# A change to a kernel

A Trainium2 kernel in raw Bass. Each change is traced through the code before it is run; then its result is given, and at the end why.

## The inputs

From the reference program:

~~~python
kernel_name = 'mk_conv_attn_hybrid_d4_conv_nhwc384_r4_16881e'
~~~

The reference program's inputs, by name, type and shape:

~~~text
x: float32 [16, 16, 16, 96]
L0_conv_ln1_w: float32 [96]
L0_conv_ln1_b: float32 [96]
L0_conv_qkv_w: float32 [96, 288]
L0_conv_qkv_b: float32 [288]
L0_conv_proj_w: float32 [96, 96]
L0_conv_proj_b: float32 [96]
L0_conv_rpb_table: float32 [225, 12]
L0_conv_ln2_w: float32 [96]
L0_conv_ln2_b: float32 [96]
L0_conv_mlp_w1: float32 [96, 384]
L0_conv_mlp_b1: float32 [384]
L0_conv_mlp_w2: float32 [384, 96]
L0_conv_mlp_b2: float32 [96]
L1_conv_n1_g: float32 [96]
L1_conv_n1_b: float32 [96]
L1_conv_w_in: float32 [96, 192]
L1_conv_b_in: float32 [192]
L1_conv_k_conv: float32 [3, 3, 1, 192]
L1_conv_on_g: float32 [192]
L1_conv_on_b: float32 [192]
L1_conv_w_out: float32 [192, 96]
L1_conv_b_out: float32 [96]
L1_conv_n2_g: float32 [96]
L1_conv_n2_b: float32 [96]
L1_conv_w1: float32 [96, 384]
L1_conv_b1: float32 [384]
L1_conv_w2: float32 [384, 96]
L1_conv_b2: float32 [96]
L2_attn_Wqkv: float32 [96, 1152]
L2_attn_Wproj: float32 [384, 96]
L2_attn_bproj: float32 [96]
L2_ffn_W1: float32 [384, 96]
L2_ffn_b1: float32 [384]
L2_ffn_W2: float32 [96, 384]
L2_ffn_b2: float32 [96]
L3_attn_Wk: float32 [96, 96]
L3_attn_Wq: float32 [96, 96]
L3_attn_Wv: float32 [96, 96]
L3_attn_Wp: float32 [96, 96]
L3_attn_bp: float32 [96]
L3_ffn_gate_w: float32 [96, 4]
L3_ffn_gate_b: float32 [4]
L3_ffn_w1: float32 [4, 96, 384]
L3_ffn_b1: float32 [4, 384]
L3_ffn_w2: float32 [4, 384, 96]
L3_ffn_b2: float32 [4, 96]
~~~

## The kernel

This version passes the check below. Parts that the changes do not touch are left out, as marked.

~~~python
from contextlib import ExitStack
import numpy as np
import concourse.bass as bass
from concourse import mybir
F32 = mybir.dt.float32
BF16 = mybir.dt.bfloat16
ALU = mybir.AluOpType
ACT = mybir.ActivationFunctionType
AX = mybir.AxisListType
P = 128
IMAGES = 16
SIDE = 16
TOK = SIDE * SIDE
C = 96
TILES = IMAGES * TOK // P
HID = 4 * C
KH = HID // P
LN_EPS = 1e-5
WS = 8
WTOK = WS * WS
# ... lines 21 to 29 left out
GIMG = IMAGES // GROUPS
GT = 2 * GIMG
EXPERTS = 4
EPS_Q = 1e-5
QB = 128.0
def after(eng, sem, count):
    if not isinstance(count, int) or count > 0:
        eng.wait_ge(sem, count)
def alone(eng, k):
    eng.wait_ge(k.started, 1)
def pairs(eng, steps, body):
    for s in range(2):
        body(s, s, s == 0)
    with eng.Fori(1, steps // 2) as g:
        for s in range(2):
            body(g * 2 + s, s, False)
class Core:
# ... lines 47 to 50 left out
    def sb(self, name, shape, dt=F32, ctx=None):
        return (ctx or self.ctx).enter_context(self.nc.sbuf_tensor(name, shape, dt))
    def sems(self, prefix, names):
        self.sem[prefix] = {n: self.nc.alloc_semaphore(name=f"{prefix}_{n}") for n in names.split()}
# ... lines 55 to 63 left out
def pipeline(eng, steps, body):
    for q in range(2):
        body(q, q, q == 0, False)
    with eng.Fori(1, steps // 2 - 1) as g:
        for q in range(2):
            body(g * 2 + q, q, False, False)
    for q in range(2):
        body(steps - 2 + q, q, False, q == 1)
def in_turn(steps, body):
    for n in range(steps):
        body(n, n % 2, n == 0, n == steps - 1)
def keep_warm(pe, k, out, times=1):
    n = out.shape[-1] // P
    for _ in range(times):
        pe.matmul(out.rearrange("p (a c) -> p a c", c=P), k.identb[:], k.causal[:, None, :].broadcast_to([P, n, P]),
                  start=True, stop=True, skip_group_check=True)
def halves(pe, out, weights, moving, **flags):
    for i in range(2):
        columns = slice(64 * i, 64 * i + 64)
        last = pe.matmul(out[columns], weights[:, columns], moving, **flags)
    return last
def exists(n, steps):
    return not isinstance(n, int) or 0 <= n < steps
def tiles_of(t, first, count):
    return t[:, bass.ds(first, count), :]
def normalise(pool, k, s, n, count, y, bias, free, tiles=None):
    if tiles is None and isinstance(n, int) and n == 0:
        for i, name in enumerate(("var", "centred", "rstd", "y") + (() if bias is None else ("xb",))):
            pool.memset(k.flags[:, i:i + 1], 0.0).then_inc(s[name], 1)
        return
    tiles = n * count if tiles is None else tiles
# ... lines 95 to 99 left out
    after(pool, s["T"], free)
# ... lines 101 to 108 left out
    if bias is not None:
        pool.tensor_tensor(x, x, bias[:, None, :].broadcast_to([P, count, C]), ALU.add).then_inc(s["xb"], 1)
def next_first_step(pool, k, s, steps):
    count, bias = k.next_norm
    pool.wait_ge(s["mv"], 4)
    normalise(pool, k, s, steps, count, k.Y[0][:, 0:count, :], bias, steps, 0)
# ... lines 115 to 122 left out
        last = dve.bn_stats(k.stats[:, t, :], k.X[:, bass.ds(n * count + t, 1), :])
# ... lines 124 to 131 left out
    for t in range(count):
        last = dve.bn_aggr(k.aggr[:, t, :], k.stats[:, t, :])
    last.then_inc(s["ag"], 1)
    dve.wait_ge(s["ag"], n + 1)
    dve.tensor_copy(tiles_of(k.MV, n * count, count), k.aggr[:, 0:count, :]).then_inc(s["mv"], 1)
def add_and_stats(dve, k, s, n, count, new):
    add_new(dve, k, s, n, count, new)
    statistics(dve, k, s, n, count)
# ... lines 140 to 146 stand in the diff
    sb = k.sb
    k.X = sb("X", [P, TILES, C])
    k.MV = sb("MV", [P, TILES, 2])
    k.ident = sb("ident", [P, P])
    k.identb = sb("identb", [P, P], BF16)
    k.causal = sb("causal", [P, P], BF16)
    k.eps = sb("eps", [P, 8, 1])
    k.minus_half = sb("minus_half", [P, 8, 1])
# ... lines 155 to 160 left out
    k.hT = [sb(f"hT{i}", [C, 512]) for i in range(2)]
    loads, table_loads = [], []
    def weight(name, shape, src, dst=None):
        t = sb(name, shape)
        loads.append((t[:] if dst is None else dst(t), src))
        return t
    def column(name, src):
        return weight(name, [src.shape[0], 1], src[:, None])
    def row(name, src):
        return weight(name, [P, src.shape[0]], src[None, :].broadcast_to([P, src.shape[0]]))
    k.g1, k.b1 = column("w_g1", a["L0_conv_ln1_w"]), column("w_b1", a["L0_conv_ln1_b"])
    k.wqkv0 = weight("w_qkv0", [P, 3 * C], a["L0_conv_qkv_w"], lambda t: t[0:C, :])
# ... lines 173 to 176 left out
    k.wp0 = weight("w_p0", [C, C], a["L0_conv_proj_w"])
    bp0 = row("w_bp0", a["L0_conv_proj_b"])
    k.bp0 = sb("bp0", [P, C])
    k.headmask = weight("headmask", [C, H0 // 3], a["headmask"])
# ... lines 181 to 184 left out
    for wx in range(2):
        for qy in range(WS):
            src = bass.AP(tensor=table.tensor, offset=qy * span * H0, ap=[[H0, WS], [span * H0, WS], [1, WS * H0]])
            p0 = wx * WTOK + qy * WS
            table_loads.append((bias0r[p0:p0 + WS].rearrange("q (y x) h -> q y (x h)", y=WS), src))
    def mlp(p, g, b, w1, b1, w2, b2):
        return dict(g=column(p + "g", g), b=column(p + "b", b), w1=weight(p + "w1", [C, HID], w1),
                    b1=weight(p + "b1", [P, KH], b1.rearrange("(k p) -> p k", p=P)),
                    w2=weight(p + "w2", [P, KH, C], w2.rearrange("(k p) c -> p k c", p=P)), b2=row(p + "b2", b2))
    stage = weight("causal_f", [P, P], a["causal"])
    loads.append((k.ident[:], a["ident"]))
    k.late = []
    first, loads = loads, k.late
    k.mlp0 = mlp("m0", a["L0_conv_ln2_w"], a["L0_conv_ln2_b"], a["L0_conv_mlp_w1"], a["L0_conv_mlp_b1"],
                 a["L0_conv_mlp_w2"], a["L0_conv_mlp_b2"])
    k.g3, k.b3 = column("w_g3", a["L1_conv_n1_g"]), column("w_b3", a["L1_conv_n1_b"])
    k.win = sb("w_in", [C, 2 * P])
    loads.append((k.win[:, 0:CI], a["L1_conv_w_in"]))
    loads.append((k.win[:, CI:2 * P], a["L1_conv_w_in"][:, P:CI]))
    k.bin, k.ong, k.onb = sb("b_in", [P, 2]), sb("on_g", [P, 2]), sb("on_b", [P, 2])
    k.kconv, k.wout = sb("k_conv", [P, 2, 9]), sb("w_out", [P, 2, C])
    k.stack2 = weight("stack2", [P, CI - P], a["stack2"])
    for j, p0, channels in ((0, 0, slice(0, P)), (1, 0, slice(P, CI)), (1, CI - P, slice(P, CI))):
        rows = slice(p0, p0 + channels.stop - channels.start)
        for t, name in ((k.bin, "b_in"), (k.ong, "on_g"), (k.onb, "on_b")):
            loads.append((t[rows, j:j + 1], a["L1_conv_" + name][channels, None]))
        loads.append((k.kconv[rows, j, :], a["L1_conv_k_conv"].rearrange("a b o p -> p (a b o)")[channels]))
        loads.append((k.wout[rows, j, :], a["L1_conv_w_out"][channels]))
    k.bout = row("b_out", a["L1_conv_b_out"])
    k.mixer = weight("mixer", [P, 2, TOK], a["mixer"].rearrange("(j p) t -> p j t", p=P))
# ... lines 215 to 218 left out
    for part, t in enumerate((k.wq2, k.wk2)):
        for p in range(PAIRS2):
            base = part * H2 * D2 + p * 2 * D2
            loads.append((t[:, p, :, 0:D2], a["L2_attn_Wqkv"][:, base:base + 2 * D2].rearrange("c (h d) -> c h d", h=2)))
    k.wv2 = weight("w_v2", [C, H2 * D2], a["L2_attn_Wqkv"][:, 2 * H2 * D2:3 * H2 * D2])
    k.wp2 = sb("w_p2", [P, PAIRS2, C])
    for h in range(2):
        for i in range(2):
            loads.append((k.wp2[64 * h + 32 * i:64 * h + 32 * i + D2 // 2, :, :],
                          a["L2_attn_Wproj"].rearrange("(p h i d) c -> h i d p c", h=2, i=2, d=D2 // 2)[h, i]))
    k.ones2 = weight("ones2", [P, 1], a["ones2"])
    k.bp2 = row("w_bp2", a["L2_attn_bproj"])
    k.fb1 = weight("f_b1", [P, KH], a["L2_ffn_b1"].rearrange("(k p) -> p k", p=P))
    k.fb2 = row("f_b2", a["L2_ffn_b2"])
    k.wqv3, k.wk3 = sb("w_qv3", [C, H3, 2 * D3]), sb("w_k3", [C, H3, 2 * D3])
    loads.append((k.wqv3[:, :, 0:D3], a["L3_attn_Wq"].rearrange("c (g d) -> c g d", d=D3)))
    loads.append((k.wqv3[:, :, D3:2 * D3], a["L3_attn_Wv"].rearrange("c (g d) -> c g d", d=D3)))
    loads.append((k.wk3[:, :, 0:D3], a["L3_attn_Wk"].rearrange("c (g d) -> c g d", d=D3)))
    k.wp3 = sb("w_p3", [P, H3, C])
    for j in range(4):
        loads.append((k.wp3[32 * j + D3:32 * j + 2 * D3, :, :], a["L3_attn_Wp"].rearrange("(g d) c -> d g c", d=D3)))
    k.rows3 = weight("rows3", [P, 3], a["rows3"])
    k.causalt = weight("causal_t", [P, P], a["causalt"])
# ... lines 242 to 248 stand in the diff
    k.lower = weight("lower", [P, EXPERTS, EXPERTS], a["lower"][None, :, :].broadcast_to([P, EXPERTS, EXPERTS]))
    k.g76, k.g19 = HID // GROUPS, C // GROUPS
    k.less1, k.less2 = sb("f_less1", [k.g76, GROUPS, C]), sb("f_less2", [k.g19, GROUPS, HID])
    k.part = sb("f_part", [P, 2, GROUPS])
    k.mean = sb("f_mean", [P, 2, GROUPS])
    k.f1 = weight("f_w1", [k.g76, GROUPS, C], a["L2_ffn_W1"][0:GROUPS * k.g76, :].rearrange("(g o) c -> o g c", g=GROUPS))
    k.f2 = weight("f_w2", [k.g19, GROUPS, HID], a["L2_ffn_W2"][0:GROUPS * k.g19, :].rearrange("(g o) c -> o g c", g=GROUPS))
    def x_load(eng, image):
        src = a["x"].rearrange("b (y i) w d -> (i w) (b y) d", i=WS)
        eng.dma_start(k.X[:, 2 * image:2 * image + 2, :], src[:, 2 * image:2 * image + 2, :]).then_inc(s[f"x{image // 4}"], 16)
    def sync(sp):
        for image in (0, 2) + tuple(range(4, IMAGES)):
            x_load(sp, image)
        sp.wait_ge(s["ones"], 1)
    def gpsimd(pool):
        pool.memset(k.eps[:], LN_EPS).then_inc(k.started, 1)
        pool.memset(k.minus_half[:], -0.5)
        for t in (k.wq2, k.wk2, k.wp2, k.wk3, k.wp3, k.part, k.ones):
            last = pool.memset(t[:], 1.0 if t is k.ones else 0.0)
        last.then_inc(s["ones"], 1)
        pool.wait_ge(s["w"], 16 * len(first))
# ... lines 270 to 275 left out
        pool.tensor_copy(k.bias0[:].rearrange("p h k -> p k h"), bias0r[:, ::-1, :]).then_inc(s["bias"], 1)
        yield
    def tensor(pe):
        pe.wait_ge(s["w"], 16 * len(first))
# ... lines 280 to 282 left out
    def scalar(act):
        for image in (1, 3):
            x_load(act, image)
        for dst, src in first:
# ... lines 287 to 289 left out
        act.wait_ge(s["w"], 16 * len(first))
# ... lines 291 to 304 left out
        last = dve.bn_stats(k.stats[:, 6 + t, :], k.X[:, 2 * i + t, None, :])
# ... lines 306 to 308 left out
        last = dve.bn_aggr(k.MV[:, 2 * i + t, :], k.stats[:, 6 + t, :])
    last.then_inc(s["mv"], 1)
def window_attention(k, bank, begin):
    nc = k.nc
    s = k.sems("wa", LN_SEMS + "late init pad bq T hT qk q kx vp v sc add mx sub exp pt pte av rec a oT oTe pj")
    with ExitStack() as ctx:
        def sb(name, shape, dt=F32):
            return k.sb("wa_" + name, shape, dt, ctx)
# ... lines 317 to 324 left out
        S = [sb(f"s{i}", [P, H0, WTOK]) for i in range(4)]
# ... lines 326 to 329 left out
        AT = sb("at", [C, TOK])
        scale = float(D0) ** -0.5
        with nc.Block() as block:
            @block.sync
            def _(sp):
                begin.sync(sp)
                for dst, src in k.late:
                    sp.dma_start(dst, src, allow_slow_non_contiguous=True).then_inc(s["late"], 16)
                sp.wait_ge(s["late"], 16 * len(k.late))
# ... lines 339 to 361 left out
            def _(pe):
                def tokens_t(n):
                    pe.wait_ge(s["y"], n + 1)
                    after(pe, s["hT"], n)
# ... lines 366 to 369 left out
                    last.then_inc(s["T"], 1)
                def queries_keys(n):
                    pe.wait_ge(s["hT"], n + 1)
# ... lines 373 to 381 left out
                def scores(u):
# ... lines 383 to 388 left out
                    for w in range(2):
                        o = (2 * t + w) * WTOK
                        for g in range(3):
                            rows = slice(32 * g, 32 * g + 32)
                            last = pe.matmul(bank[3 + g][w * WTOK:(w + 1) * WTOK, 0:G4 * WTOK], qT[n % 2][rows, o:o + WTOK],
                                             kx[n % 2][rows, :, o:o + WTOK], start=True, stop=True)
                    last.then_inc(s["sc"], 1)
                def probs_t(u, b):
                    pe.wait_ge(s["exp"], u + 1)
# ... lines 398 to 416 left out
                def outputs_t(n):
                    pe.wait_ge(s["a"], 2 * n + 2)
                    pe.wait_ge(s["hT"], min(n + 5, IMAGES))
                    for t in range(2):
                        rows = bank[0][0:C, t * P:(t + 1) * P].rearrange("p (i v c) -> p v i c", i=WS, v=2)
                        last = pe.transpose(rows, A[n % 2][:, t, :], k.ident[:])
# ... lines 423 to 458 left out
            def _(act):
# ... lines 460 to 464 left out
                def exps(u):
                    act.wait_ge(s["sub"], u + 1)
                    act.activation(S[u % 4][:], S[u % 4][:], ACT.Exp).then_inc(s["exp"], 1)
# ... lines 468 to 471 left out
                def tokens(n):
                    act.wait_ge(s["T"], n + 1)
                    after(act, s["vp"], n - 1)
                    act.activation(h2[n % 2][0:C], bank[0][0:C, 0:TOK].rearrange("p (v k) -> p v k", v=4)[:, :, None, :].broadcast_to([C, 4, 2, WTOK]),
                                   ACT.Identity, bias=k.b1[:], scale=k.g1[:]).then_inc(s["hT"], 1)
                def queries(n):
                    act.wait_ge(s["kx"], n + 1)
                    after(act, s["sc"], 2 * n - 2)
                    act.activation(qT[n % 2][:], bank[1][0:C, 0:TOK], ACT.Identity, bias=bqs[:], scale=scale).then_inc(s["q"], 1)
                def values(n):
                    act.wait_ge(s["vp"], n + 1)
                    after(act, s["av"], 2 * n - 6)
                    for half in range(2):
                        rows = slice(half * WTOK, (half + 1) * WTOK)
# ... lines 486 to 508 left out
            def _(dve):
# ... lines 510 to 533 left out
                def biased_scores(u):
                    x = S[u % 4]
                    dve.wait_ge(s["sc"], u + 1)
                    if u == 0:
                        dve.wait_ge(k.sem["set"]["bias"], 1)
# ... lines 539 to 569 left out
def mlp(k, bank, prefix, w):
    nc = k.nc
    s = k.sems(prefix, LN_SEMS + "T hT up gelu down")
    steps = TILES // 4
    with ExitStack() as ctx:
        G = [k.sb(f"{prefix}_G{i}", [P, KH, 512], F32, ctx) for i in range(2)]
        with nc.Block() as block:
# ... lines 577 to 584 left out
            def _(pe):
                def down(n, slot):
                    pe.wait_ge(s["gelu"], KH * (n + 1))
                    after(pe, s["x"], n)
                    for t in range(4):
                        for j in range(KH):
                            last = halves(pe, bank[7][:, t * C:(t + 1) * C], G[slot][:, j, t * P:(t + 1) * P], w["w2"][:, j, :],
                                          start=(j == 0), stop=(j == KH - 1))
                    last.then_inc(s["down"], 1)
                def body(n, slot, first):
# ... lines 595 to 598 left out
                    last.then_inc(s["T"], 1)
                    if not first:
                        down(n - 1, 1 - slot)
                    pe.wait_ge(s["hT"], n + 1)
                    after(pe, s["gelu"], KH * (n - 1))
                    for j in range(KH):
                        halves(pe, bank[3 * slot + j], w["w1"][:, j * P:(j + 1) * P], k.hT[slot][:], start=True, stop=True).then_inc(s["up"], 1)
# ... lines 606 to 608 left out
            def _(act):
                def body(n, slot, first):
                    after(act, s["down"], n - 1)
                    for j in range(KH):
                        act.wait_ge(s["up"], KH * n + j + 1)
                        act.activation(G[slot][:, j, :], bank[3 * slot + j][:], ACT.Gelu, bias=w["b1"][:, j:j + 1]).then_inc(s["gelu"], 1)
                pairs(act, steps, body)
            @block.vector
            def _(dve):
                def residual(n):
                    dve.wait_ge(s["down"], n + 1)
# ... lines 620 to 622 left out
                def body(n, slot, first):
                    dve.wait_ge(s["T"], n + 1)
                    after(dve, s["up"], KH * (n - 1))
                    dve.tensor_scalar(k.hT[slot][:], bank[6][0:C, :], w["g"][:], w["b"][:], ALU.mult, ALU.add).then_inc(s["hT"], 1)
# ... lines 627 to 630 left out
def conv_mixer(k, bank):
    nc = k.nc
    s = k.sems("cm", LN_SEMS + "z T hT in p taps acc1 conv ct loc mix bn2 ag2 va2 rs2 of2 z2 zT zTe out diag init")
    with ExitStack() as ctx:
        def sb(name, shape, dt=F32):
            return k.sb("cm_" + name, shape, dt, ctx)
        NARROW = CI - P
        part = (P, NARROW)
        grid = [sb(f"g{i}", [P, 2, GRID, GRID]) for i in range(2)]
        acc = [sb(f"acc{i}", [P, TOK]) for i in range(2)]
# ... lines 641 to 648 left out
        with nc.Block() as block:
# ... lines 650 to 685 left out
            def _(pe):
# ... lines 687 to 709 left out
                def tokens(n, slot):
                    pe.wait_ge(s["y"], n + 1)
                    after(pe, s["hT"], n)
                    for t in range(2):
                        last = pe.transpose(bank[0][0:C, t * P:(t + 1) * P], k.Y[slot][:, t, :], k.ident[:])
                    last.then_inc(s["T"], 1)
                def widen(n, slot):
                    pe.wait_ge(s["hT"], n + 1)
# ... lines 718 to 759 left out
            def _(act):
# ... lines 761 to 769 left out
                def tokens(n, slot):
                    act.wait_ge(s["T"], n + 1)
                    after(act, s["in"], n - 1)
                    act.activation(k.hT[slot][:, 0:TOK], bank[0][0:C, 0:TOK], ACT.Identity, bias=k.b3[:], scale=k.g3[:]).then_inc(s["hT"], 1)
# ... lines 774 to 858 left out
def full_attention(k, bank):
    nc = k.nc
    s = k.sems("fa", LN_SEMS + "sum total mean centre less sign init pad T hT pj e sc nm zt aug st exp av otr rec nrm ote out")
    with ExitStack() as ctx:
        def sb(name, shape, dt=F32):
            return k.sb("fa_" + name, shape, dt, ctx)
# ... lines 865 to 878 left out
        with nc.Block() as block:
# ... lines 880 to 895 left out
            def _(pe):
                def scores(v):
# ... lines 898 to 901 left out
                    for c in range(2):
                        for i in range(2):
                            rows = slice(64 * i, 64 * i + 64)
                            last = pe.matmul(bank[b + i][:, c * TOK:(c + 1) * TOK], A[n % 2][rows, p, c * P:(c + 1) * P],
                                             B[n % 2][rows, p, :], start=True, stop=True)
# ... lines 907 to 912 left out
                def shifted(v):
                    n, p, b = v // PAIRS2, v % PAIRS2, 2 * (v % 2)
                    pe.wait_ge(s["aug"], v + 1)
                    for c in range(2):
                        for i in range(2):
                            rows = slice(64 * i, 64 * i + 64)
                            last = pe.matmul(bank[b + i][:, c * TOK:(c + 1) * TOK], B[n % 2][rows, p, c * P:(c + 1) * P],
                                             A[n % 2][rows, p, :], start=True, stop=True)
                    last.then_inc(s["st"], 1)
                def values(v):
                    n, p = v // PAIRS2, v % PAIRS2
                    pe.wait_ge(s["exp"], v + 1)
# ... lines 925 to 927 left out
                    for c in range(2):
                        for i in range(2):
                            last = pe.matmul(bank[4 + v % 2][64 * i:64 * i + 64, 0:TOK], V[n % 2][:, c, 2 * p + i, :], E[v % 2][:, i, c, :],
                                             start=(c == 0), stop=(c == 1), skip_group_check=True)
                    last.then_inc(s["av"], 1)
                def out(n):
                    pe.wait_ge(s["ote"], PAIRS2 * (n + 1))
                    pe.wait_ge(s["hT"], min(n + 3, IMAGES))
# ... lines 936 to 940 left out
                def tokens(m):
                    pe.wait_ge(s["y"], m + 1)
                    after(pe, s["e"], 6 * m - 1)
                    for t in range(2):
                        last = pe.transpose(bank[6][0:C, t * P:(t + 1) * P], k.Y[m % 2][:, t, :], k.ident[:])
                    last.then_inc(s["T"], 1)
                def project(m, j, b):
                    if j == 0:
                        pe.wait_ge(s["hT"], m + 1)
                    if j < 4:
                        for i in range(2):
                            w = (k.wq2 if j < 2 else k.wk2)[:, 2 * (j % 2) + i, :, :].rearrange("c h d -> c (h d)")
                            last = pe.matmul(bank[b][:, i * TOK:(i + 1) * TOK], w, k.hT[m % 2][:, 0:TOK], start=True, stop=True)
                    else:
                        last = pe.matmul(bank[b][:, 0:H2 * D2], k.hT[m % 2][:, (j - 4) * P:(j - 3) * P], k.wv2[:], start=True, stop=True)
                    last.then_inc(s["pj"], 1)
                def work(v):
                    n, p = v // PAIRS2, v % PAIRS2
                    m, fetch = n + 1, n + 1 < IMAGES
                    if p == 0:
                        if fetch:
                            tokens(m)
# ... lines 963 to 981 left out
                tokens(0)
# ... lines 983 to 995 left out
            def _(act):
                def exps(v):
                    b = 2 * (v % 2)
                    act.wait_ge(s["st"], v + 1)
                    after(act, s["av"], v - 1)
                    act.activation(E[v % 2][:], k.banks[:, b:b + 2, :].rearrange("p i (c q) -> p i c q", c=2), ACT.Exp).then_inc(s["exp"], 1)
                def tokens(m):
                    act.wait_ge(s["T"], m + 1)
                    after(act, s["pj"], 6 * (m - 1))
                    act.activation(k.hT[m % 2][:, 0:TOK], bank[6][0:C, 0:TOK], ACT.Copy).then_inc(s["hT"], 1)
                def project(m, j, b):
                    act.wait_ge(s["pj"], 6 * m + j + 1)
                    pair = slice(2 * (j % 2), 2 * (j % 2) + 2)
                    if j == 0:
                        after(act, s["st"], PAIRS2 * (m - 1))
                    if j < 2:
                        act.activation(A[m % 2][:, pair, :], bank[b][:].rearrange("p (a b) -> p a b", a=2), ACT.Copy, scale=scale).then_inc(s["e"], 1)
                    elif j < 4:
                        act.activation(B[m % 2][:, pair, :], bank[b][:].rearrange("p (a b) -> p a b", a=2), ACT.Identity, bias=k.ones2[:]).then_inc(s["e"], 1)
# ... lines 1015 to 1020 left out
                tokens(0)
                for j in range(5):
                    project(0, j, (7, 0, 1, 2, 6)[j])
                for v in range(UNITS + 1):
# ... lines 1025 to 1028 left out
                    if p == 0:
                        if fetch:
                            tokens(m)
# ... lines 1032 to 1042 left out
            def _(dve):
# ... lines 1044 to 1085 left out
                for v in range(UNITS + 2):
# ... lines 1087 to 1089 left out
                    if v in (1, 2):
                        rows, w = ((k.g76, k.f1), (k.g19, k.f2))[v - 1]
                        dve.tensor_reduce(k.part[0:rows, v - 1, :], w[:], AX.X, ALU.add).then_inc(s["sum"], 1)
# ... lines 1093 to 1098 left out
                    if p == 2 and n >= 1:
                        statistics(dve, k, s, n - 1, 2)
                    if UNITS - 5 <= v < UNITS:
                        signs(v - UNITS + 5)
                statistics(dve, k, s, IMAGES - 1, 2)
def binary_ffn(k, bank, ctx, nxt):
    s = k.sem["bf"]
    def sb(name, shape, dt=F32):
        return k.sb("bf_" + name, shape, dt, ctx)
# ... lines 1108 to 1114 stand in the diff
    def scales(dve, i, g, src, done):
        dve.wait_ge(s[src], g + 1)
        dve.tensor_scalar(cc[:, i, 3:4], ar[:, i:i + 1], EPS_Q, None, ALU.add).then_inc(s[f"top{i}"], 1)
        dve.wait_ge(s[f"top{i}"], g + 1)
        dve.reciprocal(cc[:, i, 0:1], cc[:, i, 3:4]).then_inc(s[f"inv{i}"], 1)
        dve.tensor_scalar(cc[:, i, 1:2], cc[:, i, 3:4], (QB - EPS_Q) / QB, None, ALU.mult)
        dve.tensor_scalar(cc[:, i, 2:3], cc[:, i, 3:4], -(QB - EPS_Q) / QB, None, ALU.mult)
        dve.wait_ge(s[f"inv{i}"], g + 1)
        dve.tensor_scalar(cc[:, i, 0:1], cc[:, i, 0:1], QB, None, ALU.mult).then_inc(s[done], 1)
    def gpsimd(pool):
# ... lines 1125 to 1129 left out
        for g in range(GROUPS):
            normalise(pool, k, s, g, GT, k.Y[g % 2][:, 0:GT, :], None, g - 1)
        for _ in run:
            pass
    def tensor(pe):
        def up(g):
            pe.wait_ge(s["hT"], g + 1)
            for j in range(KH):
                for i in range(2):
                    u = 2 * j + i
                    after(pe, s["h"], 6 * g + u - 3)
                    halves(pe, bank[2 + u % 4][:, 0:half], w1T[:, j * P:(j + 1) * P], hT[:, i * half:(i + 1) * half], start=True, stop=True).then_inc(s["up"], 1)
        def down(g):
            pe.wait_ge(s["gelu"], KH * (g + 1))
            after(pe, s["z"], 2 * g)
            after(pe, s["ar2"], g)
            for t in range(GT):
                for j in range(KH):
                    last = halves(pe, bank[6 + t // 3][:, (t % 3) * C:(t % 3 + 1) * C], H[g % 2][:, j, t * P:(t + 1) * P], w2T[:, j, :],
                                  start=(j == 0), stop=(j == KH - 1))
            last.then_inc(s["down"], 1)
        def tokens(g):
            pe.wait_ge(s["y"], g + 1)
            after(pe, s["hT"], g)
            for t in range(GT):
                last = pe.transpose(bank[t // 3][0:C, (t % 3) * P:(t % 3 + 1) * P], k.Y[g % 2][:, t, :], k.ident[:])
            last.then_inc(s["T"], 1)
        def spread(i, b):
            return halves(pe, bank[b][:, half:half + P], am[:, i:i + 1].broadcast_to([P, P]), k.ident[:], start=True, stop=True)
        for g in range(GROUPS):
            last = pe.transpose(bank[1][0:C, g * k.g76:(g + 1) * k.g76], k.f1[:, g, :], k.ident[0:k.g76, 0:k.g76])
            for j in range(KH):
# ... lines 1162 to 1164 left out
        tokens(0)
        run = nxt.tensor(pe)
        for g in range(GROUPS + 1):
            if g < GROUPS:
                up(g)
            if g + 1 < GROUPS:
                tokens(g + 1)
            if g >= 1:
                down(g - 1)
# ... lines 1174 to 1188 left out
    def scalar(act):
        def tokens(g):
            act.wait_ge(s["T"], g + 1)
            after(act, s["up"], 6 * g)
            for i in range(2):
                last = act.activation(hT[:, i * half:(i + 1) * half], bank[i][0:C, 0:half], ACT.Copy)
            last.then_inc(s["hT"], 1)
        tokens(0)
        run = nxt.scalar(act)
        for g in range(GROUPS):
            after(act, s["down"], g - 1)
            for j in range(KH):
                for i in range(2):
                    u = 2 * j + i
                    act.wait_ge(s["up"], 6 * g + u + 1)
                    act.activation(H[g % 2][:, j, i * half:(i + 1) * half], bank[2 + u % 4][:, 0:half], ACT.Identity, bias=k.fb1[:, j:j + 1]).then_inc(s["h"], 1)
            if g + 1 < GROUPS:
                tokens(g + 1)
            else:
                next(run)
            for j in range(KH):
                act.wait_ge(s["clip"], KH * g + j + 1)
                act.activation(H[g % 2][:, j, :], H[g % 2][:, j, :], ACT.Gelu, scale=cc[:, 0, 0:1]).then_inc(s["gelu"], 1)
        for _ in run:
            pass
    def vector(dve):
# ... lines 1215 to 1219 left out
        dve.tensor_copy(w2T[:, :, 0:GROUPS * k.g19], bank[2][:, 0:KH * P].rearrange("p (j c) -> p j c", j=KH)[:, :, 0:GROUPS * k.g19]).then_inc(s["twe"], 1)
        def hidden_max(g):
            dve.wait_ge(s["h"], 6 * (g + 1))
            after(dve, s["bc1"], g)
            dve.tensor_reduce(am[:, 0:1], H[g % 2][:], AX.XY, ALU.max, apply_absolute_value=True).then_inc(s["am"], 1)
        def hidden_clip(g):
            dve.wait_ge(s["bc1"], g + 1)
            after(dve, s["gelu"], KH * g)
# ... lines 1228 to 1230 left out
            for j in range(KH):
                dve.tensor_scalar(H[g % 2][:, j, :], H[g % 2][:, j, :], cc[:, 0, 1:2], cc[:, 0, 2:3], ALU.min, ALU.max).then_inc(s["clip"], 1)
        def output(g):
            dve.wait_ge(s["down"], g + 1)
# ... lines 1235 to 1241 left out
        def quantised_output(g):
# ... lines 1243 to 1249 left out
            x = tiles_of(k.X, g * GT, GT)
            dve.scalar_tensor_tensor(out=x, in0=Z[:], scalar=cc[:, 1, 0:1], in1=x, op0=ALU.mult, op1=ALU.add).then_inc(s["x"], 1)
            statistics(dve, k, s, g, GT)
# ... lines 1253 to 1266 left out
def causal_attention(k, bank, ctx, nxt):
# ... lines 1268 to 1274 left out
    def sb(name, shape, dt=F32):
        return k.sb("ca_" + name, shape, dt, ctx)
# ... lines 1277 to 1289 left out
    def strip(j, n=2 * D3):
        return slice(32 * j, 32 * j + n)
    def cols(h, lo, hi):
        return slice(h * TOK + lo * P, h * TOK + hi * P)
    def gpsimd(pool):
# ... lines 1295 to 1304 left out
        pool.wait_ge(prev["T"], GROUPS)
        for m in range(NG):
            pool.wait_ge(prev["mv"], min(-(-8 * (m + 1) // GT), GROUPS))
# ... lines 1308 to 1310 left out
    def tensor(pe):
        def scores(u, p, c):
            n, h = u // UN, u % UN // 2
            for jj in range(2):
                j = 2 * p + jj
                pe.matmul(bank[j][:, c * P:(2 * c + 1) * P], A[n % 2][strip(j, D3), cols(h, c, c + 1)],
                          B[n % 2][strip(j, D3), cols(h, 0, c + 1)], start=(c == 0), stop=False, skip_group_check=True)
# ... lines 1318 to 1328 left out
        def products(u):
# ... lines 1330 to 1346 left out
            if old:
                if u == 1:
                    pe.wait_ge(s["cmask"], 1)
                masked(1 - p, causalT).then_inc(s["st"], 1)
# ... lines 1351 to 1355 left out
        def values(step):
            n, h = step // H3, step % H3
            pe.wait_ge(s["exp"], 2 * step + 2)
# ... lines 1359 to 1368 left out
        def tokens(m, i):
            if i == 0:
                pe.wait_ge(s["y"], m + 1)
                after(pe, s["abe"], 6 * m)
                after(pe, s["v"], 3 * m)
            elif m == 1:
                pe.wait_ge(prev["z"], 2 * GROUPS)
            for t in range(4):
                last = pe.transpose(bank[(5 if m else 0) + i][0:C, t * P:(t + 1) * P], k.Y[m % 2][:, 4 * i + t, :], k.ident[:])
            last.then_inc(s["T"], 1)
        def project(m, q, b, i):
            if q == 0 and i == 0:
                pe.wait_ge(s["hT"], 2 * m + 2)
# ... lines 1382 to 1392 left out
        def out(n, i):
            if i == 0:
                if n == NG - 1:
                    pe.wait_ge(k.sem["ex"]["gate"], 1)
# ... lines 1397 to 1456 left out
        for i in range(2):
            tokens(0, i)
# ... lines 1459 to 1490 left out
    def scalar(act):
        def exps(u):
            act.wait_ge(s["st"], u + 1)
            after(act, s["av"], u // 2 - 1)
            p = u % 2
            act.activation(E[u // 2 % 2][:, 2 * p:2 * p + 2, :], k.banks[:, 2 * p:2 * p + 2, 0:3 * P], ACT.Exp).then_inc(s["exp"], 1)
        def tokens(m, i):
            act.wait_ge(s["T"], 2 * m + i + 1)
            after(act, s["ab"], 6 * m)
            act.activation(k.hT[i][:], bank[(5 if m else 0) + i][0:C, :], ACT.Copy).then_inc(s["hT"], 1)
        def project(m, q, b):
            act.wait_ge(s["ab"], 6 * m + q + 1)
            if q in (0, 3):
                after(act, s["st"], UN * (m - 1))
# ... lines 1505 to 1509 left out
            else:
                act.activation(dst, src, ACT.Identity, bias=k.rows3[:, 1:2]).then_inc(s["abe"], 1)
# ... lines 1512 to 1522 left out
        def work(u):
            n, slot = u // UN, u % UN
            m, fetch, write = n + 1, n + 1 < NG, n >= 1
            if slot == 0 and fetch:
                tokens(m, 0)
                tokens(m, 1)
# ... lines 1529 to 1537 left out
        tokens(0, 0)
        tokens(0, 1)
# ... lines 1540 to 1557 left out
    def vector(dve):
# ... lines 1559 to 1566 left out
        def shift(u):
            n, h, p = u // UN, u % UN // 2, u % 2
            half = slice(64 * p, 64 * p + 64)
# ... lines 1570 to 1619 left out
        for _ in run:
            pass
    return Stage(gpsimd, tensor, scalar, vector)
def experts(k, bank, ctx, out):
    s = k.sem["ex"]
    prev = k.sem["ca"]
    steps = TILES // 4
    order = [(n, n % 2, n == 0, n == steps - 1) for n in range(steps)]
# ... lines 1628 to 1633 stand in the diff
    one = sb("one", [P, 4, 1])
    ge = sb("ge", [P, 4, EXPERTS, EXPERTS])
# ... lines 1636 to 1642 stand in the diff
        def bias(n, slot):
            own = L[slot]
            b = k.eb2[:, :, None, :]
            wide = [P, 4, C]
            pool.wait_ge(s["gate"], GATE * (n + 1))
            after(pool, s["xb"], n)
            pool.tensor_tensor(tmp[0][:], b[:, 0].broadcast_to(wide), own[:, :, 0:1].broadcast_to(wide), ALU.mult).then_inc(s["g4"], 1)
            for e in range(1, EXPERTS):
                u = (EXPERTS - 1) * n + e
                after(pool, s["g5"], u - 1)
                pool.tensor_tensor(tmp[1][:], b[:, e].broadcast_to(wide), own[:, :, e:e + 1].broadcast_to(wide), ALU.mult).then_inc(s["g3"], 1)
                pool.wait_ge(s["g4"], n + 1)
                after(pool, s["g3"], u)
                pool.tensor_tensor(tmp[0][:], tmp[0][:], tmp[1][:], ALU.add).then_inc(s["g5"], 1)
            x = k.X[:].rearrange("p (s t) c -> p s t c", t=4)[:, bass.ds(n, 1), :, :]
            alone(pool, k)
            pool.wait_ge(s["g5"], (EXPERTS - 1) * (n + 1))
            pool.tensor_tensor(x, x, tmp[0][:, None, :, :], ALU.add).then_inc(s["xb"], 1)
        def norm(n, slot):
            pool.wait_ge(prev["mv"], n + 1)
            if n < 2:
                pool.wait_ge(prev["T"], 6 + 2 * n)
            normalise(pool, k, s, n, 4, k.Y[slot][:, 0:4, :], None, n - 1, 4 * n)
        norm(0, 0)
        for n, slot, first, last in order:
            if not last:
                norm(n + 1, 1 - slot)
            bias(n, slot)
        yield
    def tensor(pe):
        def tokens(n, slot):
            pe.wait_ge(s["y"], n + 1)
            after(pe, s["hT"], n)
            if n < 2:
                pe.wait_ge(prev["x"], 6 + 2 * n)
            for t in range(4):
                last = pe.transpose(bank[6][0:C, t * P:(t + 1) * P], k.Y[slot][:, t, :], k.ident[:])
            last.then_inc(s["T"], 1)
        def gate(n, slot):
            pe.wait_ge(s["hT"], n + 1)
            after(pe, s["gate"], GATE * (n - 1) + 1)
# ... lines 1684 to 1703 stand in the diff
        yield
# ... lines 1705 to 1740 stand in the diff
        yield
# ... lines 1742 to 1753 stand in the diff
            dve.wait_ge(s["gl"], n + 1)
            after(dve, s["xb"], n - 1)
            after(dve, s["acc"], 4 * EXPERTS * (n - 1))
            dve.tensor_tensor(L[slot][:], bank[7][:, 0:4 * EXPERTS].rearrange("p (t e) -> p t e", e=EXPERTS),
                              k.gb[:, None, :].broadcast_to(full), ALU.add).then_inc(s["gate"], 1)
            dve.wait_ge(s["gate"], GATE * n + 1)
            dve.tensor_reduce(one[:, :, 0], L[slot][:], AX.X, ALU.max).then_inc(s["gate"], 1)
            dve.wait_ge(s["gate"], GATE * n + 2)
            dve.tensor_tensor(L[slot][:], L[slot][:], one[:].broadcast_to(full), ALU.subtract).then_inc(s["gate"], 1)
        def top2(n, slot):
            w = L[slot]
            dve.wait_ge(s["exp"], n + 1)
            dve.tensor_reduce(one[:, :, 0], w[:], AX.X, ALU.add).then_inc(s["gate"], 1)
            dve.wait_ge(s["gate"], GATE * n + 4)
            dve.reciprocal(one[:], one[:]).then_inc(s["gate"], 1)
            dve.wait_ge(s["gate"], GATE * n + 5)
            dve.tensor_tensor(w[:], w[:], one[:].broadcast_to(full), ALU.mult).then_inc(s["gate"], 1)
            dve.wait_ge(s["gate"], GATE * n + 6)
            other, own = w[:, :, None, :].broadcast_to(square), w[:, :, :, None].broadcast_to(square)
            dve.tensor_tensor(ge[:], other, own, ALU.is_ge).then_inc(s["gate"], 1)
            dve.tensor_tensor(gt[:], other, own, ALU.is_gt).then_inc(s["gate"], 1)
            dve.wait_ge(s["gate"], GATE * n + 8)
            dve.tensor_tensor(ge[:], ge[:], k.lower[:, None, :, :].broadcast_to(square), ALU.mult).then_inc(s["gate"], 1)
            dve.wait_ge(s["gate"], GATE * n + 9)
            dve.tensor_tensor(gt[:], gt[:], ge[:], ALU.max).then_inc(s["gate"], 1)
            dve.wait_ge(s["gate"], GATE * n + 10)
            dve.tensor_reduce(rank[:], gt[:], AX.X, ALU.add).then_inc(s["gate"], 1)
            dve.wait_ge(s["gate"], GATE * n + 11)
            dve.tensor_scalar(rank[:], rank[:], 2.0, None, ALU.is_lt).then_inc(s["gate"], 1)
            dve.wait_ge(s["gate"], GATE * n + 12)
            dve.tensor_tensor(w[:], w[:], rank[:], ALU.mult).then_inc(s["gate"], 1)
            dve.wait_ge(s["gate"], GATE * n + 13)
            dve.tensor_reduce(one[:, :, 0], w[:], AX.X, ALU.add).then_inc(s["gate"], 1)
            dve.wait_ge(s["gate"], GATE * n + 14)
            dve.tensor_scalar(one[:], one[:], 1e-9, None, ALU.add).then_inc(s["gate"], 1)
            dve.wait_ge(s["gate"], GATE * n + 15)
            dve.reciprocal(one[:], one[:]).then_inc(s["gate"], 1)
            dve.wait_ge(s["gate"], GATE * n + 16)
            dve.tensor_tensor(w[:], w[:], one[:].broadcast_to(full), ALU.mult).then_inc(s["gate"], 1)
        def accumulate(n, e, slot):
            u = EXPERTS * n + e
# ... lines 1795 to 1801 stand in the diff
                dve.scalar_tensor_tensor(out=x, in0=bank[4 + e % 2][:, None, t * C:(t + 1) * C], scalar=L[slot][:, t, e:e + 1],
                                         in1=x, op0=ALU.mult, op1=ALU.add).then_inc(s["acc"], 1)
        logits(0, 0)
        yield
        top2(0, 0)
        yield
        for n, slot, first, last in order:
            if not first:
                accumulate(n - 1, EXPERTS - 1, 1 - slot)
            accumulate(n, 0, slot)
            if not last and not first:
                logits(n + 1, 1 - slot)
            accumulate(n, 1, slot)
            if not last:
                logits(1, 1) if first else top2(n + 1, 1 - slot)
            accumulate(n, 2, slot)
            if first:
                top2(1, 1)
# ... lines 1820 to 1826 stand in the diff
    return Stage(gpsimd, tensor, scalar, vector, sync)
def build(nc, a, out):
    with ExitStack() as ctx:
        k = Core(nc, ctx)
        k.banks = ctx.enter_context(nc.psum_tensor("bank", [P, 8, 512], F32))
        bank = [k.banks[:, i, :] for i in range(8)]
        begin = setup(k, bank, a)
        phases = ((window_attention, (begin,), None), (mlp, ("ml0", k.mlp0), (4, k.mlp0["b2"])), (conv_mixer, (), (2, k.bout)),
                  (mlp, ("ml1", k.mlp1), (4, k.mlp1["b2"])), (full_attention, (), (2, k.bp2)))
        for i, (phase, more, norm) in enumerate(phases):
            k.next_norm = phases[i + 1][2] if phase is not full_attention else (GT, None)
            phase(k, bank, *more)
            k.end_phase()
# ... lines 1840 to 1845 stand in the diff
            with nc.Block() as block:
                @block.gpsimd
                def _(pool):
                    bf.gpsimd(pool)
                @block.tensor
                def _(pe):
                    bf.tensor(pe)
                @block.scalar
                def _(act):
# ... lines 1855 to 1859 left out
                def _(sp):
                    ex.sync(sp)
# ... lines 1862 to 1864 left out
def constants():
# ... lines 1866 to 1871 left out
    return {
# ... lines 1873 to 1881 left out
        "lower": (np.arange(EXPERTS)[None, :] < np.arange(EXPERTS)[:, None]).astype(f),
# ... lines 1883 to 1895 left out
~~~

## The check

Each version is built for the chip and then run in the instruction-level simulator with its race detector on. The run must end, and the outputs must be finite and agree with the reference within bounds. A version can fail by a data race, a semaphore race, a deadlock, NaN or inf, wrong values, a read of memory that it has not written, or a refusal by the build. The simulator fills memory that was never written with NaN and refuses most reads of bytes that still belong to an earlier tile.

## Change 1, to the kernel above

~~~diff
--- before.py
+++ after.py
@@ -140,7 +140,7 @@
 LN_SEMS = "var centred rstd y xb x bn ag mv "
 BF_SEMS = LN_SEMS + "tw twe T hT up h am bc1 ar1 c1 clip gelu down z am2 bc2 ar2 c2 zc top0 inv0 top1 inv1"
 CA_SEMS = LN_SEMS + "init cmask pad T hT ab abe vt v sc nm zt aug st exp av otr rec nrm ote pj oc bt"
-EX_SEMS = LN_SEMS + "T hT gl gate exp up gelu down acc g3 g4 g5 st"
+EX_SEMS = LN_SEMS + "T hT hx0 hx1 gl gate exp up gelu down acc g3 g4 g5 st"
 def setup(k, bank, a):
     nc = k.nc
     s = k.sems("set", "x0 x1 x2 x3 w wr pad ones bv bvwp bp cst bias bn ag mv")
@@ -242,7 +242,11 @@
     k.bp3 = row("w_bp3", a["L3_attn_bp"])
     k.gw = weight("w_gate", [C, EXPERTS], a["L3_ffn_gate_w"])
     k.gb = row("b_gate", a["L3_ffn_gate_b"])
-    k.ew1 = weight("e_w1", [C, EXPERTS, HID], a["L3_ffn_w1"].rearrange("e c h -> c e h"))
+    k.ew1 = sb("e_w1", [P, EXPERTS * KH, P])
+    loads.append((k.ew1[0:C].rearrange("c (e j) h -> c e (j h)", e=EXPERTS), a["L3_ffn_w1"].rearrange("e c h -> c e h")))
+    for i in range(KH):
+        e, j = divmod(4 * i + 3, KH)
+        loads.append((k.ew1[C:P, KH * i:KH * i + KH, :], a["L3_ffn_w1"][e, :, j * P:(j + 1) * P].rearrange("(g p) h -> p g h", p=32)))
     k.eb1 = weight("e_b1", [P, EXPERTS, KH], a["L3_ffn_b1"].rearrange("e (k p) -> p e k", p=P))
     k.ew2 = weight("e_w2", [P, EXPERTS, KH, C], a["L3_ffn_w2"].rearrange("e (k p) c -> p e k c", p=P))
     k.eb2 = weight("e_b2", [P, EXPERTS, C], a["L3_ffn_b2"][None, :, :].broadcast_to([P, EXPERTS, C]))
@@ -1108,7 +1112,7 @@
     w1T = sb("w1T", [C, HID])
     w2T = sb("w2T", [P, KH, C])
     hT = sb("hT", [C, GT * P])
-    H = [sb(f"H{i}", [P, KH, GT * P]) for i in range(2)]
+    H = k.H
     Z = sb("Z", [P, GT, C])
     am, ar, cc = sb("am", [P, 2]), sb("ar", [P, 2]), sb("cc", [P, 2, 4])
     half = GT * P // 2
@@ -1628,6 +1632,7 @@
     GATE = 17
     NB = 4
     UP = EXPERTS * KH
+    QUADS = UP // NB
     def sb(name, shape, dt=F32):
         return k.sb("ex_" + name, shape, dt, ctx)
     L = [sb(f"L{i}", [P, 4, EXPERTS]) for i in range(2)]
@@ -1636,7 +1641,8 @@
     gt = sb("gt", [P, 4, EXPERTS, EXPERTS])
     rank = sb("rank", [P, 4, EXPERTS])
     tmp = [sb(f"tmp{i}", [P, 4, C]) for i in range(2)]
-    G = [sb(f"G{i}", [P, KH, 512]) for i in range(2)]
+    G = sb("G", [P, 8, 512])
+    HX = [t[:, :, 0:512] for t in k.H]
     full = [P, 4, EXPERTS]
     square = [P, 4, EXPERTS, EXPERTS]
     def gpsimd(pool):
@@ -1684,20 +1690,30 @@
             for t in range(4):
                 last = halves(pe, bank[7][:, t * EXPERTS:(t + 1) * EXPERTS], k.hT[slot][:, t * P:(t + 1) * P], k.gw[:], start=True, stop=True)
             last.then_inc(s["gl"], 1)
-        def up(n, e, slot):
-            for j in range(KH):
-                v = KH * e + j
-                after(pe, s["gelu"], UP * n + v + 1 - NB)
-                halves(pe, bank[v % NB], k.ew1[:, e, j * P:(j + 1) * P], k.hT[slot][:], start=True, stop=True).then_inc(s["up"], 1)
-        def down(n, e):
-            u = EXPERTS * n + e
-            pe.wait_ge(s["gelu"], KH * (u + 1))
-            after(pe, s["acc"], 4 * (u - 1))
-            for t in range(4):
-                for j in range(KH):
-                    last = halves(pe, bank[4 + e % 2][:, t * C:(t + 1) * C], G[e % 2][:, j, t * P:(t + 1) * P], k.ew2[:, e, j, :],
-                                  start=(j == 0), stop=(j == KH - 1))
-            last.then_inc(s["down"], 1)
+        def up(n, i, slot):
+            pe.wait_ge(s["hT"], n + 1)
+            pe.wait_ge(s[f"hx{slot}"], 16 * KH * (n // 2 + 1))
+            after(pe, s["gelu"], UP * n + NB * i)
+            for turn in range(KH):
+                for b in range(NB):
+                    strip = (b + turn) % KH if b < KH else KH
+                    rows = slice(32 * strip, 32 * strip + 32)
+                    v = NB * i + b if b < KH else KH * i + turn
+                    moving = k.hT[slot][rows, :] if b < KH else HX[slot][rows, turn, :]
+                    last = pe.matmul(bank[b][:], k.ew1[rows, v, :], moving, start=(turn == 0), stop=(turn == KH - 1), skip_group_check=True)
+            last.then_inc(s["up"], 1)
+        def down(n, i):
+            for b in range(NB):
+                v = NB * i + b
+                e, j = divmod(v, KH)
+                u = EXPERTS * n + e
+                pe.wait_ge(s["gelu"], UP * n + v + 1)
+                if j == 0:
+                    after(pe, s["acc"], 4 * (u - 1))
+                for t in range(4):
+                    last = halves(pe, bank[4 + e % 2][:, t * C:(t + 1) * C], G[:, (UP * n + v) % 8, t * P:(t + 1) * P], k.ew2[:, e, j, :],
+                                  start=(j == 0 and t == 0), stop=(j == KH - 1), skip_group_check=True)
+                last.then_inc(s["down"], 1)
         tokens(0, 0)
         yield
         gate(0, 0)
@@ -1705,36 +1721,35 @@
         pe.wait_ge(prev["exp"], 2 * H3 * IMAGES // 4)
         up(0, 0, 0)
         yield
-        up(0, 1, 0)
         yield
         for n, slot, first, last in order:
-            for e in range(EXPERTS):
-                if not (first and e < 2):
-                    up(n, e, slot)
-                if e:
-                    down(n, e - 1)
+            for i in range(QUADS):
+                if not first or i:
+                    up(n, i, slot)
+                if i == first and not last:
+                    tokens(n + 1, 1 - slot)
+                if i:
+                    down(n, i - 1)
                 elif not first:
-                    down(n - 1, EXPERTS - 1)
-                if e == first and not last:
-                    tokens(n + 1, 1 - slot)
-                if e == 1 + first and not last:
+                    down(n - 1, QUADS - 1)
+                if i == QUADS - 1 and not last:
                     gate(n + 1, 1 - slot)
-        down(steps - 1, EXPERTS - 1)
+        down(steps - 1, QUADS - 1)
     def scalar(act):
         def tokens(n, slot):
             act.wait_ge(s["T"], n + 1)
-            after(act, s["up"], UP * (n - 1))
+            after(act, s["up"], QUADS * (n - 1))
             after(act, s["gl"], n - 1)
             act.activation(k.hT[slot][:], bank[6][0:C, :], ACT.Copy).then_inc(s["hT"], 1)
         def exps(n, slot):
             act.wait_ge(s["gate"], GATE * n + 3)
             act.activation(L[slot][:], L[slot][:], ACT.Exp).then_inc(s["exp"], 1)
-        def gelus(n, e):
-            u = EXPERTS * n + e
-            after(act, s["down"], u - 1)
-            for j in range(KH):
-                act.wait_ge(s["up"], KH * u + j + 1)
-                act.activation(G[e % 2][:, j, :], bank[(KH * e + j) % NB][:], ACT.Gelu, bias=k.eb1[:, e, j:j + 1]).then_inc(s["gelu"], 1)
+        def gelus(n, i):
+            v = UP * n + NB * i
+            act.wait_ge(s["up"], QUADS * n + i + 1)
+            for b in range(NB):
+                after(act, s["down"], v + b - 7)
+                act.activation(G[:, (v + b) % 8, :], bank[b][:], ACT.Gelu, bias=k.eb1[:, (NB * i + b) // KH, (NB * i + b) % KH:(NB * i + b) % KH + 1]).then_inc(s["gelu"], 1)
         tokens(0, 0)
         yield
         exps(0, 0)
@@ -1742,12 +1757,12 @@
         gelus(0, 0)
         yield
         for n, slot, first, last in order:
-            for e in range(EXPERTS):
-                if not first or e:
-                    gelus(n, e)
-                if e == first and not last:
+            for i in range(QUADS):
+                if not first or i:
+                    gelus(n, i)
+                if i == first and not last:
                     tokens(n + 1, 1 - slot)
-                if e == 2 + first and not last:
+                if i == 1 + first and not last:
                     exps(n + 1, 1 - slot)
     def vector(dve):
         def logits(n, slot):
@@ -1795,7 +1810,7 @@
             if e == 0:
                 dve.wait_ge(s["xb"], n + 1)
                 dve.wait_ge(s["gate"], GATE * (n + 1))
-            dve.wait_ge(s["down"], u + 1)
+            dve.wait_ge(s["down"], KH * (u + 1))
             after(dve, s["acc"], 4 * u)
             for t in range(4):
                 x = k.X[:, bass.ds(n * 4 + t, 1), :]
@@ -1820,7 +1835,16 @@
         accumulate(steps - 1, EXPERTS - 1, 1)
     def sync(sp):
         dst = out.rearrange("b (y i) c d -> (i c) (b y) d", y=2)
+        def fourth_strip(n):
+            sp.wait_ge(s["hT"], n + 1)
+            after(sp, s["up"], QUADS * (n - 1))
+            for g in range(KH):
+                sp.dma_start(HX[n % 2][C:P, g, :], k.hT[n % 2][32 * g:32 * g + 32, :]).then_inc(s[f"hx{n % 2}"], 16)
+        fourth_strip(0)
+        fourth_strip(1)
         for n in range(steps):
+            if n + 2 < steps:
+                fourth_strip(n + 2)
             sp.wait_ge(s["acc"], 4 * EXPERTS * (n + 1))
             sp.dma_start(dst[:, 4 * n:4 * n + 4, :], k.X[:, 4 * n:4 * n + 4, :]).then_inc(s["st"], 16)
         sp.wait_ge(s["st"], 16 * steps)
@@ -1840,6 +1864,7 @@
         with ExitStack() as own:
             for name, sems in (("bf", BF_SEMS), ("ca", CA_SEMS), ("ex", EX_SEMS)):
                 k.sems(name, sems)
+            k.H = [k.sb(f"bf_H{i}", [P, KH, GT * P], F32, own) for i in range(2)]
             ex = experts(k, bank, own, out)
             ca = causal_attention(k, bank, own, ex)
             bf = binary_ffn(k, bank, own, ca)
~~~

### Trace

1. Hunks in order:
- `EX_SEMS` gains `hx0 hx1`.
- `k.ew1` becomes `[P, 12, P]`: one load fills rows 0:96, three fill entries 0..8 of rows 96:128.
- bf's `H` becomes `k.H`, allocated before `experts`.
- `QUADS = 3` is added. `G` becomes one `[P, 8, 512]` ring. `HX` views `k.H` columns 0:512.
- PE `up` uses 32-row strips into banks 0..3, and `down` goes by v into banks 4/5. `tokens` and `gate` move.
- ACT waits and `gelus` are recounted, and `exps` moves.
- DVE waits for `KH * (u + 1)`.
- SP gains `fourth_strip`.
- `build` allocates `k.H`.

2. Weights. For i=0, `divmod(3, 3)` gives e=1, j=0. For i=1, v=7 gives e=2, j=1. For i=2, v=11 gives e=3, j=2. Destination rows 96:128, entries 3i..3i+2, receive the three 32-row groups of that block. Rows 0:96 entry 3e+j hold the normal block. All four loads enter `loads`, which is `k.late` by then, and SP waits `16 * len(k.late)`. Every byte is written before use.

3. Products of `up(n, i)`. Bank 0 uses strips 0,1,2 at turns 0,1,2; bank 1 uses 1,2,0; bank 2 uses 2,0,1. Each pairs `ew1[rows, 4i+b]` with the same rows of `hT`, so C=96 is covered once. Bank 3 uses rows 96:128, entry 3i+turn, with `HX[slot][96:128, turn]`, a copy of `hT[32*turn:32*turn+32]`. The sum is block v=4i+3. Start partitions are 0/32/64/96, and both operands share them. `start` at turn 0 clears a bank that turns 1 and 2 then accumulate over.

4. Can two row tiles meet in one bank? The Trainium skill's PSUM page forbids simultaneous access from different row tiles. Bank 0 at turn 0 is strip 0, at turn 1 strip 1. Strip 1 is first occupied by bank 1's turn 0, issued after bank 0's turn 0. The TensorE page says matmuls start and end in program order. The next user of bank 0 therefore queues behind a later matmul on its own strip. Bank 1 (strip 1, then 2) and bank 2 (strip 2, then 0 behind bank 0's turn 1) behave alike; bank 3 never changes strip. The rotation separates them, though this remains the least certain hardware point.

5. `hx` counts. For n=0, three DMAs bring `hx0` to 48; `up(0, .)` waits 48. For n=2, `16 * 3 * 2 = 96`. Could n=2's increments fill n=0's wait? `fourth_strip(2)` waits `hT >= 3`; ACT's third copy waits `up >= QUADS*(2-1) = 3`, and those ups already waited for 48. No mixing. HX slot reuse waits `up >= 3`, so the reads are over. The DMA's read of `hT[0]` finishes before `up` n=0, hence before ACT overwrites it.

6. HX over bf's `H`. Is any access of bf still open when SP writes? SP waits ex `hT >= 1`, and ACT waits ex `T`, incremented by PE's `tokens(0, 0)`, which itself waits `prev["x"] >= 6`. bf's last `down(GROUPS - 1)` reads H on PE. Whether it precedes ex's transposes depends partly on unprinted placement. The printed nesting starts ex inside ca and waits for three groups of ca's residuals, which points to well after bf. DVE clips and ACT Gelus of H feed those downs through `clip` and `gelu`.

7. `G` ring. Writer `(v + b) % 8` with v=12n+4i; reader `(UP*n + v) % 8`. At n=1, v=0 both give 4. Entry 8 reuses slot 0 and waits `down >= 1`; entry 12 waits 5; the last, 95, waits 88. Each equals "previous occupant consumed". Banks 0..3 are reused after `gelu >= 12n+4i`, all earlier Gelus.

8. `down` flags. `start` only at j=0, t=0, for both column halves, so each half clears its own quadrants. t=1..3 at j=0 find clear bits and overwrite; j=1,2 add. By the PSUM page this is the valid first-only idiom, on disjoint columns. For u, `acc >= 4*(u-1)` means u-2 was evacuated from that bank. DVE waits 3(u+1): u=0 waits 3, u=31 waits 96, the total.

9. Early use of bank 5. `down(0, 0)` now includes v=3, e=1, j=0, with `acc` count 0 and `gelu >= 4`, where ACT emits those Gelus before a yield. Could ca's output still be read from bank 5? PE's `tokens(1, 1)` now stands before `down(0, 0)` and waits `prev["x"] >= 8`, all of ca's residual additions (four groups, two each). That closes it. Bank 3 in `up(0, 0)` follows the wait for all ca exponentials; some other ca uses of bank 3 are in left out lines.

10. Deadlock, n=0. PE: up(0,1) needs gelu 4; tokens(1); down(0,0); up(0,2) needs gelu 8; down(0,1), whose v=6 needs acc 4, met from down 3; then gate(1). DVE: accumulate(0,0), accumulate(0,1) at down 6, logits(1). ACT: gelus(0,2) need down up to 4, then exps(1) after logits. PE: up(1,0) needs gelu 12 and hx1 48, then down(0,2). No cycle.

11. Middle n. ACT at i=1 waits for logits(n+1), which needs gate(n+1). PE reaches it through up(n,2) (gelu 12n+8, already issued) and down(n,1), whose v=6 needs accumulate(n,0), satisfied by down 12n+3. DVE runs logits(n+1) directly after accumulate(n,0). down(n,2) then needs accumulate(n,1), met by down 12n+6. The chain closes.

12. SP. Before storing n it waits `hT >= n+3`; ACT reaches tokens(n+2) in trip n+1 with no dependence on stores. At n=6 and 7 no strip is fetched. Final downs: `down(7, 2)` follows the loop. Progress is assured.

13. Space and yields. `ew1` keeps 6144 bytes, `G` grows from 12288 to 16384, and `k.H` keeps its size; the total cannot be formed. PE keeps its number of yields, so interleaving with ca is preserved. `tokens(1)` writes bank 6 after `hT >= 1`, as its reader requires.

14. The riskiest new access is SP's write of HX into `k.H` and PE's read at rows 96:128, closed by `pe.wait_ge(s[f"hx{slot}"], 16 * KH * (n // 2 + 1))` and SP's `up` wait. The early bank 5 write is closed by the moved `tokens`. The remaining doubt lies in the row tiles sharing banks and in hidden ca bank uses. A pass is the forecast.

Verdict before the run: it passes the check (chance of passing: 77 in 100).

### Result

The version failed with a data race.

~~~text
PsumBankConflict: PSUM bank conflict (core 0): PE WRITE(bank) and the earlier PE WRITE(bank) both use PSUM bank 0, partitions 0-31, and nothing orders them: the earlier instruction is PE instruction #4809 and engine PE is only synchronized with PE instructions through #4800. PSUM collision: two Tensor Engine matmuls from different row tiles (stationary operands at SBUF partitions 0 and 32, tiling mode 32x128) write the same PSUM bank quadrant (partitions 0-127 and 0-127) without ordering. The PE array runs different row tiles of one tiling mode concurrently; on trn2 this is NRT error 1004 (PSUM_COLLISION) at 4 or more fp32 columns per matmul and silently wrong sums at 1-2 columns.
Prior Instruction I-11889 :  PE Matmult wait:S[ex_hx0]>=48 out=[dt.float32@bank_set:[[4096, 128], [1, 512]]] in=[dt.float32@hT0_set:[[512, 32], [1, 512]], dt.float32@e_w1_set:[[1536, 32], [1, 128]]] start_tensor_calc=True stop_tensor_calc=False tile_size=(32, 128) tile_position=(0, 0) 
Current Instruction I-11893 :  PE Matmult out=[dt.float32@bank_set:[[4096, 128], [1, 512]]] in=[dt.float32@hT0_set+16384:[[512, 32], [1, 512]], dt.float32@e_w1_set+49152:[[1536, 32], [1, 128]]] start_tensor_calc=False stop_tensor_calc=False tile_size=(32, 128) tile_position=(32, 0) 
~~~

## Trying a fix

The message names two matmuls of `up(0, 0)` on bank 0. The earlier, #4809, is turn 0 on `hT0` rows 0:32 and `ew1` entry 0. The current one, I-11893, is turn 1 on rows 32:64. Four matmuls lie between their starts, and PE is synchronized only through #4800. `strip = (b + turn) % KH` moves banks 0, 1 and 2 to another row tile each turn with no wait. Step 4 relied on queue order, which does not order row tiles. A repair needs a wait on a completed semaphore, or an explicit drain, between turns. Each turn's last matmul can supply the semaphore, covering all three banks. Bank 3 keeps strip 3, and successive `up` calls are separated by `gelu`. Keeping one strip per bank would lose the contraction over C, so the wait goes here.

~~~diff
--- before.py
+++ after.py
@@ -141,5 +141,5 @@
 BF_SEMS = LN_SEMS + "tw twe T hT up h am bc1 ar1 c1 clip gelu down z am2 bc2 ar2 c2 zc top0 inv0 top1 inv1"
 CA_SEMS = LN_SEMS + "init cmask pad T hT ab abe vt v sc nm zt aug st exp av otr rec nrm ote pj oc bt"
-EX_SEMS = LN_SEMS + "T hT hx0 hx1 gl gate exp up gelu down acc g3 g4 g5 st"
+EX_SEMS = LN_SEMS + "T hT hx0 hx1 gl gate exp turn up gelu down acc g3 g4 g5 st"
 def setup(k, bank, a):
     nc = k.nc
@@ -1696,4 +1696,6 @@
             after(pe, s["gelu"], UP * n + NB * i)
             for turn in range(KH):
+                if turn:
+                    pe.wait_ge(s["turn"], (KH - 1) * (QUADS * n + i) + turn)
                 for b in range(NB):
                     strip = (b + turn) % KH if b < KH else KH
@@ -1702,5 +1704,5 @@
                     moving = k.hT[slot][rows, :] if b < KH else HX[slot][rows, turn, :]
                     last = pe.matmul(bank[b][:], k.ew1[rows, v, :], moving, start=(turn == 0), stop=(turn == KH - 1), skip_group_check=True)
-            last.then_inc(s["up"], 1)
+                last.then_inc(s["up" if turn == KH - 1 else "turn"], 1)
         def down(n, i):
             for b in range(NB):
~~~

Each call adds two to `turn`, so call `QUADS * n + i` waits for 2c+1 and 2c+2, each already issued by PE. No other engine is needed, and `up` still rises once per call. Every strip change on a bank then follows completed writes. One more semaphore is allocated. The remaining risk is a second fault that the early stop hid, chiefly a left-out use of bank 3 by `causal_attention` or the views over `k.H`. Chance of passing: 80 in 100.

The patched version passed the check.

The run confirms the patched version passes in the simulator; it was not run on a chip. The patch cures the fault. It orders more than needed: each turn waits for all four matmuls of the turn before, bank 3's included, while the strips within a turn stay free to overlap. "Four matmuls lie between their starts" is false: three do, those of banks 1, 2 and 3. "Keeping one strip per bank would lose the contraction over C" holds only without copies of the other rows: bank 3 keeps strip 3 and still covers C through `HX`.

## Why change 1 failed

The Trainium skill's PSUM page, quoting AWS, states the rule: different row tiles may not access one PSUM bank at the same time, and software must synchronise them. Before the change, each matmul of `up` took all 96 rows from partition 0, so `up` wrote each bank from one row tile only.

The page and the message give error 1004 for colliding writes of 4 or more columns; these have 512. Harm is likely on a chip, although this rotated order was not run there.

The trace in hindsight. Step 4 went wrong. It quoted the rule on row tiles and then closed it with "The rotation separates them", inferred from "The TensorE page says matmuls start and end in program order". Order of starts and ends does not make one write finish before the next begins. The same page shows row tiles starting about 4 ns apart and running concurrently, and a matmul's drain overlapping the next one's fill.

The step was also wrong about bank 2 on its own terms: the last matmul on strip 0 before bank 2's turn 1 is bank 0's turn 0, issued before bank 2's turn 0, so bank 2 does not behave alike.

The printed `up` has no wait between its turns and one increment at the end, while `rows` moves to another strip on the same bank. That was enough to find the fault before the run.

Step 14 named the HX copy as the riskiest access and left the bank sharing as residual doubt. The recounts of `hx`, `G`, `acc` and `down` in steps 5, 7 and 8 stand, and the patched version leaves those counts alone.

To carry over: when a change lets matmuls of different row tiles of one tiling mode write the same quadrant of one PSUM bank, accumulating or not, check that before the later one stands a wait on a semaphore that shows the earlier one complete, or an explicit drain; queue order and rotating the banks do not count as ordering between such row tiles.
